# A change to a kernel

A Trainium2 kernel in Tile. Each change is traced through the code before it is run; then its result is given, and at the end why.

## The inputs

From the reference program:

~~~python
kernel_name = 'mk_conv_preact_d4_conv_nchw16_f64d04'
~~~

The reference program's inputs, by name, type and shape:

~~~text
x: float32 [16, 16, 256, 256]
L0_conv_weight: float32 [16, 16, 3, 3]
L1_conv_filter_w: float32 [16, 16, 5]
L2_conv_ty: float32 [1, 256]
L2_conv_tx: float32 [1, 256]
L2_conv_weights_pole1: complex64 [16, 16, 4]
L2_conv_weights_pole2: complex64 [16, 16, 4]
L2_conv_weights_residue: complex64 [16, 16, 4, 4]
L3_conv_weight_int8: float32 [16, 16, 3, 3]
L3_conv_scale_weight: float32 [16]
L3_conv_bias: float32 [16]
~~~

## The kernel

This version passes the check below. Parts that the changes do not touch are left out, as marked.

~~~python
from contextlib import ExitStack
import numpy as np
import concourse.bass as bass
import concourse.tile as tile
from concourse import bass_isa, mybir
from concourse._compat import with_exitstack
F32 = mybir.dt.float32
BF16 = mybir.dt.bfloat16
AF = mybir.ActivationFunctionType
ALU = mybir.AluOpType
AX = mybir.AxisListType
PSUM = bass.MemoryType.PSUM
DRAM = bass.MemoryType.DRAM
P = 128
C = 16
S = 8
R = 32
RC = 8
N = 256
NX = 129
NP = 4
KP = C * NP
ROUND = 12582912.0
TWO_PI = float(np.float32(2.0 * np.pi))
BELOW_TWO_PI = 6.283185
# ... lines 26 to 31 left out
    def cos(a, b):
        return np.cos(2.0 * np.pi * (np.outer(a, b) % N) / N)
    def sin(a, b):
        return np.sin(2.0 * np.pi * (np.outer(a, b) % N) / N)
# ... lines 36 to 81 left out
    at, where, cols = 0, {}, []
# ... lines 83 to 90 left out
CONST, ROWS, WHERE = constants()
def bc(ap, axis, count):
    ap = ap.unsqueeze(axis)
    shape = list(ap.shape)
    shape[axis] = count
    return ap.to_broadcast(shape)
@with_exitstack
def layers(ctx, tc, x, w0, w1, w3, sw, bias, ty, tx, p1a, p1b, p1c, p2a, p2b, p2c, resa, resb,
           const, rows, out):
    nc = tc.nc
    B = x.shape[0]
    BK = B * C
    BG = 4
    dram = ctx.enter_context(tc.tile_pool(name="dram", bufs=1, space=DRAM))
    x2d = [dram.tile([C, N, N], F32, tag=f"x2d{b}", name=f"x2d{b}") for b in range(B)]
    x3d = [dram.tile([C, N, N], F32, tag=f"x3d{b}", name=f"x3d{b}") for b in range(B)]
    alphad = dram.tile([N, 2, 2, 8, B // BG, NX, BG], F32, tag="alphad", name="alphad")
    mixd = dram.tile([N // 2, 4, C, 2, 2, B, 32], F32, tag="mixd", name="mixd")
    keep = ctx.enter_context(tc.tile_pool(name="keep", bufs=1))
    small = ctx.enter_context(tc.tile_pool(name="small", bufs=4))
    def table(pool, name):
        at, n = WHERE[name]
        t = pool.tile([P, n], F32, tag=f"c_{name}", name=f"c_{name}")
        nc.sync.dma_start(t, const[:, at : at + n])
        return t
    def tt(eng, o, a, b, op):
        eng.tensor_tensor(o, a, b, op)
    V, Q = nc.vector, nc.gpsimd
    MUL, ADD, SUB = ALU.mult, ALU.add, ALU.subtract
    strip = table(keep, "strip").rearrange("p (m s) -> p m s", s=S)
    bc2 = keep.tile([P, B, 8, 2], F32, tag="bc2", name="bc2")
    so = keep.tile([P, 1], F32, tag="so", name="so")
    bi = keep.tile([P, 1], F32, tag="bi", name="bi")
    nc.sync.dma_start(so, sw)
    nc.sync.dma_start(bi, bias)
    def rsqrt(pool, dst, var, shape):
        s = pool.tile(shape, F32, tag="rs_s", name="rs_s")
        r = pool.tile(shape, F32, tag="rs_r", name="rs_r")
        nc.scalar.activation(s, var, AF.Sqrt)
        V.reciprocal(r, s)
        tt(V, r, r, var, MUL)
        tt(V, r, r, s, ADD)
        V.tensor_scalar(r, r, 0.5, None, MUL)
        V.reciprocal(dst, r)
    def strip_weights(pool, src, taps, dtype, name, parts):
        raw = pool.tile([P, taps, C], F32, tag=f"{name}r", name=f"{name}r")
        nc.sync.dma_start(raw, src)
        n = sum(c for _, _, c, _ in parts)
        w = pool.tile([P, n, P], dtype, tag=name, name=name)
        for to, frm, count, m in parts:
            for i in range(count):
                tt(Q, w[:, to + i, :].rearrange("p (o s) -> p o s", s=S), bc(raw[:, frm + i, :], 2, S),
                   bc(strip[:, m, :], 1, C), MUL)
        return w
    def taps3x3(w, flip):
        taps = []
        for dy in (0, -1, 1):
            for dx in (0, -1, 1):
                ky, kx = (1 - dy, 1 - dx) if flip else (1 + dy, 1 + dx)
                far = None if dy == 0 else w[:, (9 if dy < 0 else 12) + kx, :]
                taps.append((dy, dx, w[:, 3 * ky + kx, :], far))
        return taps
    def conv(psum, v, taps, done):
        for t in range(R // 2):
            ps = psum.tile([P, 2, N], F32, tag="ps_c", name="ps_c")
# ... lines 156 to 168 left out
    def by_strip(d):
        return d.rearrange("c (s r) w -> (c s) r w", s=S)
    SL = 32
    CH = 4
    SC = SL // CH
    W1 = 264
    U = N + 3
    def by_slot(d, r, s0, n):
        return d.rearrange("c (y s r) w -> (c y) s r w", y=2, r=4)[:, s0 : s0 + n, r, :]
    quads = [slice(32 * r, 32 * r + 32) for r in range(4)]
    halves = [slice(0, 64), slice(64, 128)]
    with ExitStack() as es:
        wp = es.enter_context(tc.tile_pool(name="a_w", bufs=1))
        xp = es.enter_context(tc.tile_pool(name="a_x", bufs=2 * CH))
        op = es.enter_context(tc.tile_pool(name="a_o", bufs=3))
        sp = es.enter_context(tc.tile_pool(name="a_s", bufs=2))
        cp = es.enter_context(tc.tile_pool(name="a_c", bufs=4))
        ps_0 = es.enter_context(tc.tile_pool(name="a_ps_0", bufs=3, space=PSUM))
        ps_1 = es.enter_context(tc.tile_pool(name="a_ps_1", bufs=2, space=PSUM))
        ps_s = es.enter_context(tc.tile_pool(name="a_ps_s", bufs=1, space=PSUM))
        group, first, ones = table(wp, "group4"), table(wp, "first"), table(wp, "ones")
        wt0 = wp.tile([P, 12, 64], F32, tag="wt0", name="wt0")
        nc.sync.dma_start(wt0, w0)
        wt1 = wp.tile([P, 6 * 64], F32, tag="wt1", name="wt1")
        nc.sync.dma_start(wt1, w1)
        va, vb = (wp.tile([P, SL, N + 2], F32, tag=k, name=k) for k in ("va", "vb"))
        v1 = wp.tile([P, (SL + 1) * W1 + 8], F32, tag="v1", name="v1")
# ... lines 196 to 198 left out
        def cell(n, name):
            return cp.tile([P, n], F32, tag=name, name=name)
        class Chain:
            def __init__(self):
                self.mv = cell(6, "mv")
                self.m3 = self.mv.rearrange("p (k m) -> p k m", m=2)
                Q.memset(self.mv, 0.0)
            def take(self, k, st, pads=None):
                mv = self.m3[:, k, :]
                V.bn_aggr(mv, st.rearrange("p a b -> p (a b)"))
                if pads is not None:
                    f = U / N
                    d, e = cell(1, "pd"), cell(1, "pe")
                    Q.tensor_scalar(d, mv[:, 0:1], pads, None, SUB)
                    tt(Q, e, d, d, MUL)
                    Q.tensor_scalar(mv[:, 0:1], d, f, pads, MUL, ADD)
                    Q.tensor_scalar(e, e, 1.0 - f, mv[:, 1:2], MUL, ADD)
                    Q.tensor_scalar(mv[:, 1:2], e, f, None, MUL)
            def means(self):
                ps = ps_s.tile([P, 16], F32, tag="ps_gn", name="ps_gn")
                nc.tensor.matmul(ps[:, 0:6], lhsT=group, rhs=self.mv, start=True, stop=True)
                gm = self.gm = cell(6, "gm")
                V.tensor_copy(gm, ps[:, 0:6])
                self.g3 = gm.rearrange("p (k m) -> p k m", m=2)
                self.d, self.nm = cell(3, "gd"), cell(3, "nm")
                tt(Q, self.d, self.m3[:, :, 0], self.g3[:, :, 0], SUB)
                tt(Q, self.d, self.d, self.d, MUL)
                Q.tensor_scalar(self.nm, self.g3[:, :, 0], -1.0, None, MUL)
            def spreads(self):
                ps = ps_s.tile([P, 16], F32, tag="ps_gn", name="ps_gn2")
                nc.tensor.matmul(ps[:, 0:3], lhsT=group, rhs=self.d, start=True, stop=True)
                self.var, self.s = cell(3, "gv"), cell(3, "sq")
                V.scalar_tensor_tensor(self.var, ps[:, 0:3], 1e-5, self.g3[:, :, 1], ADD, ADD)
                nc.scalar.activation(self.s, self.var, AF.Sqrt)
            def roots(self):
                r, self.rs, self.bias = cell(3, "rr"), cell(3, "rs"), cell(1, "bi")
                V.reciprocal(r, self.s)
                tt(V, r, r, self.var, MUL)
                tt(V, r, r, self.s, ADD)
                V.tensor_scalar(r, r, 0.5, None, MUL)
                V.reciprocal(self.rs, r)
                tt(V, self.bias, self.nm[:, 0:1], self.rs[:, 0:1], MUL)
            def select(self):
                rn = cell(2, "rn")
                Q.tensor_copy(rn[:, 0:1], self.rs[:, 2:3])
                Q.tensor_scalar(rn[:, 1:2], self.nm[:, 2:3], 2.0, None, MUL)
                self.sel = cp.tile([P, 8, 2], F32, tag="sel", name="sel")
                tt(Q, self.sel, bc(rn, 1, 8), bc(first, 2, 2), MUL)
            def to_all(self, b):
                ps = ps_s.tile([P, 16], F32, tag="ps_gn", name="ps_b")
                nc.tensor.matmul(ps, lhsT=ones, rhs=self.sel.rearrange("p a b -> p (a b)"), start=True, stop=True)
                V.tensor_copy(bc2[:, b, :, :].rearrange("p a b -> p (a b)"), ps)
        class Sample:
            pass
        def new_sample(b):
            o = Sample()
            o.b, o.xt, o.outs = b, [None] * CH, []
            o.st0, o.st1 = (sp.tile([P, SL // 2, 6], F32, tag=k, name=f"{k}_{b}") for k in ("st0", "st1"))
            return o
        def load(o, c):
            o.xt[c] = xp.tile([P, SC, N], F32, tag="xt", name=f"xt{o.b}_{c}")
            for r in range(4):
                nc.sync.dma_start(o.xt[c][quads[r]], by_slot(x[o.b], r, SC * c, SC))
        def see(o, c, part):
            for t in range(2 * part, 2 * part + 2):
                V.bn_stats(o.st0[:, SC // 2 * c + t, :], o.xt[c][:, 2 * t : 2 * t + 2, :].rearrange("p a b -> p (a b)"))
        def windows(o, g, c):
            def act(rows_, slots, src):
                scale, bias = g.rs[rows_, 0:1], g.bias[rows_]
                nc.scalar.activation(va[rows_, slots, 1 : 1 + N], src, AF.Identity, bias=bias, scale=scale)
                for to, frm in ((0, N - 1), (1 + N, 0)):
                    Q.tensor_scalar(va[rows_, slots, to : to + 1], src[:, :, frm : frm + 1], scale, bias, MUL, ADD)
# ... lines 271 to 275 left out
            yield
            n = SC if c + 1 < CH else SC - 1
            act(q3, slice(s0 + 1, s0 + 1 + n), o.xt[c][q3, 0:n, :])
            yield
            nc.sync.dma_start(vb[32:96, s0 : s0 + SC, :], va[32:96, s0 : s0 + SC, :])
            lo = max(s0, 1)
            for q_ in (quads[0], q3):
                nc.sync.dma_start(vb[q_, lo - 1 : s0 + SC - 1, :], va[q_, lo : s0 + SC, :])
                if c == 0:
                    nc.sync.dma_start(vb[q_, SL - 1 : SL, :], va[q_, 0:1, :])
            yield
        def layer0(o, t):
            ps = ps_0.tile([P, 2, N], F32, tag="ps_0", name="ps_0")
            for j in range(3):
                for h, (v, edge) in enumerate(((va, 0), (vb, SL - 1))):
# ... lines 291 to 293 left out
                    for k, (lo, hi, w) in enumerate(work):
                        nc.tensor.matmul(ps[halves[h], lo:hi, :], lhsT=wt0[:, w, :],
                                         rhs=v[:, 2 * t + lo : 2 * t + hi, j : j + N],
                                         start=j == 0 and k == 0, stop=j == 2 and hi == 2)
            k = 2 * t % SC
            xr = o.xt[2 * t // SC][:, k : k + 2, :]
            tt(V, xr, xr, ps, ADD)
            V.bn_stats(o.st1[:, t, :], xr.rearrange("p a b -> p (a b)"))
        def scaled(o, g):
            o.g = g
            o.w1 = sp.tile([P, 6 * 64], F32, tag="w1s", name="w1s")
            Q.tensor_scalar(o.w1, wt1, g.rs[:, 1:2], None, MUL)
            tt(Q, o.w1[:, 0:P], o.w1[:, 0:P], eye, ADD)
        def skewed(o, c, r, on_v=False):
            q_ = quads[r]
            to = v1s[q_, SC * c : SC * c + SC, 7 - r : 7 - r + N]
            if on_v:
                V.tensor_scalar(to, o.xt[c][q_], o.g.nm[q_, 1:2], None, ADD)
            else:
                nc.scalar.activation(to, o.xt[c][q_], AF.Identity, bias=o.g.nm[q_, 1:2])
            if c + 1 == CH and r == 3:
                Q.tensor_copy(v1s[0:64, SL, :], v1s[0:64, 0, :])
        def layer1(o, t):
            ps = ps_1.tile([P, 2, 512], F32, tag="ps_1", name="ps_1")
            for k in range(2):
                s = 2 * t + k
                before, after = (s - 1, 128) if s else (SL - 1, 192), (s + 1, 256 if s + 1 < SL else 320)
                for first_, pair in ((True, ((s, 4, 0), (s, 4, 64))),
                                     (False, ((before[0], 0, before[1]), (after[0], 8, after[1])))):
                    for h, (at, shift, w) in enumerate(pair):
                        lo = at * W1 + shift
                        nc.tensor.matmul(ps[halves[h], k, 0:U], lhsT=o.w1[:, w : w + 64], rhs=v1[:, lo : lo + U],
                                         start=first_, stop=not first_)
            k = 2 * t % SC
            if k == 0:
                o.outs.append(op.tile([P, SC, U], F32, tag="x2s", name="x2s"))
            to, mu = o.outs[-1][:, k : k + 2, :], o.g.g3[:, 1, 0:1]
            if t < T // 2 - 1:
                nc.scalar.activation(to, ps[:, :, 0:U], AF.Identity, bias=mu)
            else:
                V.tensor_scalar(to, ps[:, :, 0:U], mu, None, ADD)
        def leave(o, c):
            for r in range(4):
                q_ = quads[r]
                for lo, n in ((0, 3 - r), (U - r, r)):
                    if n:
                        Q.tensor_copy(o.outs[c][q_, :, lo : lo + n], bc(bc(o.g.g3[q_, 1, 0], 1, SC), 2, n))
            for r in range(4):
                Q.dma_start(by_slot(x2d[o.b], r, SC * c, SC), o.outs[c][quads[r], :, 3 - r : 3 - r + N])
            if c == 0:
                o.st2 = sp.tile([P, SL, 6], F32, tag="st2", name=f"st2_{o.b}")
        def leave_stats(o, slots):
            for s_ in slots:
                if s_ < SL:
                    V.bn_stats(o.st2[:, s_, :], o.outs[s_ // SC][:, s_ % SC, :])
        es.enter_context(tc.manual_schedule(engines={
            mybir.EngineType.PE, mybir.EngineType.DVE, mybir.EngineType.Activation, mybir.EngineType.Pool}))
        T = SL // 2
        LAG = 5
        def half0(b):
            past = samples[b - 1] if b else None
            older = samples[b - 2] if b > 1 else None
            nxt = new_sample(b + 1) if b + 1 < B else None
            samples.append(nxt)
            for t in range(T):
                layer0(samples[b], t)
                if past:
                    for k in range(4 * t // 3, min(4 * (t + 1) // 3, 16)):
                        skewed(past, k // 4, k % 4)
                if older and t < LAG:
                    leave_stats(older, range(2 * (T - LAG + t), 2 * (T - LAG + t) + 2))
                if nxt:
                    if t in (4, 7, 10, 13):
                        load(nxt, (t - 4) // 3)
                    if t > 7 and (t - 8) % 3 < 2:
                        see(nxt, (t - 8) // 3, (t - 8) % 3)
        def half1(b):
            o = samples[b] if b < B else None
            past = samples[b - 1] if b else None
            nxt = samples[b + 1] if b + 1 < B else None
            older = samples[b - 2] if b > 1 else None
            g = Chain()
            w = (step for c in range(CH) for step in windows(nxt, g, c)) if nxt else iter(())
            for t in range(T):
                if past:
# ... lines 379 to 383 left out
                if t == 0:
                    if o:
                        g.take(1, o.st1)
                    if older:
                        g.take(2, older.st2, older.g.g3[:, 1, 0:1])
                if nxt and 1 <= t < 3:
                    see(nxt, CH - 1, t - 1)
                if nxt and t == 3:
                    g.take(0, nxt.st0)
                if t == 4:
# ... lines 394 to 396 left out
                if t == 6:
                    g.roots()
                if t == 13 and o:
                    scaled(o, g)
                if t > 6:
                    next(w, None)
                    next(w, None)
                if older and t == 10:
                    g.select()
                if older and t == 12:
                    g.to_all(b - 2)
        samples = [new_sample(0)]
# ... lines 409 to 418 left out
        for c in range(CH):
            for _ in windows(samples[0], g, c):
                pass
        for b in range(B):
            half0(b)
# ... lines 424 to 437 left out
    late = ctx.enter_context(tc.tile_pool(name="late", bufs=1))
    gall = late.tile([P, B, P], F32, tag="gall", name="gall")
    def over_step(pool, t, name):
        d = pool.tile([P, 2], F32, tag=f"d_{name}", name=f"d_{name}")
        nc.sync.dma_start(d, t[:, 0:2].to_broadcast([P, 2]))
        r = pool.tile([P, 1], F32, tag=f"r_{name}", name=f"r_{name}")
        tt(V, r, d[:, 1:2], d[:, 0:1], SUB)
        V.tensor_scalar(r, r, float(N), None, MUL)
        V.reciprocal(r, r)
        return r
    FC = 8
    HC = 2
    new = lambda pool, shape, name: pool.tile([P, *shape], F32, tag=name, name=name)
    between = ExitStack()
    late2 = between.enter_context(tc.tile_pool(name="late2", bufs=1))
    t2 = new(late2, [HC, C, NX, 2], "t2")
    wy = new(late2, [N], "wy")
    pyr, pyi, py2 = (new(late2, [HC, C], k) for k in ("pyr", "pyi", "py2"))
    mod, alone, imag, real = (table(late2, k) for k in ("mod", "alone", "imag", "real"))
    blocks = [slice(k * P // 4, (k + 1) * P // 4) for k in range(4)]
    def sums_over_q(pool, psum):
        turn, turn_q = table(pool, "turn"), table(pool, "turn_q")
        vi = table(pool, "vi").rearrange("p (v i) -> p v i", v=2)
        wx = new(pool, [NX], "wx")
        for w, t, lo, n in ((wy, ty, 0, N), (wx, tx, 2 * N, NX)):
            rs = over_step(pool, t, f"c{lo}")
            for v in range(2):
                nc.sync.dma_start(w[64 * v : 64 * v + 64],
                                  rows[:, lo + v * n : lo + (v + 1) * n].to_broadcast([64, n]))
            V.tensor_scalar(w, w, rs, TWO_PI, MUL, MUL)
        pxr, pxi, px2 = (new(pool, [HC, C], k) for k in ("pxr", "pxi", "px2"))
        cf = new(pool, [HC * C, 4, NP], "cf")
        for k, at in enumerate(blocks):
            nc.sync.dma_start(pyr[at], p1c[0])
# ... lines 472 to 474 left out
        for v in range(2):
            nc.sync.dma_start(cf[64 * v : 64 * v + 64].rearrange("p n m q -> p (n m q)"), resb)
        yield
        for t, k in ((pyi, 0), (pxi, 0)):
            V.tensor_scalar(t, t, turn[:, k : k + 1], None, MUL)
# ... lines 480 to 482 left out
        V.tensor_scalar(pxr, pxr, turn[:, 3:4], None, MUL)
        tt(Q, cf, cf, bc(bc(turn_q, 1, HC * C), 3, NP), MUL)
        yield
        KQ = 4
        for h in range(HC):
            for k0 in range(0, C, KQ):
                e, g = new(pool, [KQ, NX], "qe"), new(pool, [KQ, NX], "qg")
                of = lambda c: bc(c[:, h, k0 : k0 + KQ], 2, NX)
                tt(Q, e, bc(wx, 1, KQ), of(pxi), SUB)
                nc.scalar.activation(g, e, AF.Square)
                tt(Q, g, g, of(px2), ADD)
                yield
                V.reciprocal(g, g)
                yield
                V.scalar_tensor_tensor(e, e, turn[:, 2:3], of(pxr), MUL, ADD)
                tt(V, e, e, g, MUL)
                w = new(pool, [2 * KQ, 2, 8, 8], "qw")
                c0 = h * C + k0
                for v in range(2):
                    tt(Q, w[:, :, v], bc(cf[:, c0 : c0 + KQ].rearrange("p n (m r) q -> p (n m) (r q)", m=2), 3, 8),
                       bc(bc(vi[:, v], 1, 8), 1, 2 * KQ), MUL)
                yield
                for k in range(KQ):
                    ps = psum.tile([P, 512], F32, tag="ps_a", name="ps_t")
                    for m in range(2):
                        nc.tensor.matmul(ps[:, m * NX : (m + 1) * NX], start=m == 0, stop=m == 1, rhs=e[:, k],
                                         lhsT=w[:, 2 * k + m].rearrange("p v r i -> p (v r i)"), skip_group_check=True)
                    nc.scalar.copy(t2[:, h, k0 + k].rearrange("p x r -> p r x"),
                                   ps[:, 0 : 2 * NX].rearrange("p (r x) -> p r x", r=2))
                    if k % 2:
                        yield
        a = new(pool, [HC, C], "qa")
        Q.tensor_copy(a, t2[:, :, :, 0, 0])
        Q.tensor_scalar(t2[:, :, :, 0, 0], t2[:, :, :, 0, 1], -1.0, None, MUL)
        Q.tensor_copy(t2[:, :, :, 0, 1], a)
        yield
    with ExitStack() as es:
        wp = es.enter_context(tc.tile_pool(name="b_w", bufs=1))
        ps_y = es.enter_context(tc.tile_pool(name="b_ps_y", bufs=3, space=PSUM))
        ps_a = es.enter_context(tc.tile_pool(name="b_ps_a", bufs=3, space=PSUM))
        ps_d = es.enter_context(tc.tile_pool(name="b_ps_d", bufs=2, space=PSUM))
# ... lines 524 to 526 left out
        hats = [wp.tile([P, 2, C, 2, KP], F32, tag=f"hat{m}", name=f"hat{m}") for m in range(2)]
        rt = wp.tile([P, C, 2, KP], F32, tag="rt", name="rt")
        xp = es.enter_context(tc.tile_pool(name="b_x", bufs=4))
        up = es.enter_context(tc.tile_pool(name="b_u", bufs=3))
        yp = es.enter_context(tc.tile_pool(name="b_y", bufs=3))
        ap_ = es.enter_context(tc.tile_pool(name="b_a", bufs=3))
        with ExitStack() as tmp:
            tp = tmp.enter_context(tc.tile_pool(name="b_t", bufs=1))
            full = table(tp, "full").rearrange("p (h m f) -> p h m f", m=2, h=2)
            nat, diag = table(tp, "nat"), table(tp, "diag")
            for m, (t, pole) in enumerate(((ty, p1b), (tx, p2b))):
                rs = over_step(tp, t, f"b{m}")
                w = tp.tile([P, 2], F32, tag=f"wn{m}", name=f"wn{m}")
                V.tensor_scalar(w, nat, rs, TWO_PI, MUL, MUL)
                pr, pi, h = (tp.tile([P, C * KP], F32, tag=k, name=f"{k}{m}") for k in ("pr", "pi", "h"))
                nc.sync.dma_start(pr, pole[0:1, :].to_broadcast([P, C * KP]))
                nc.sync.dma_start(pi, pole[1:2, :].to_broadcast([P, C * KP]))
                re, im, nre = (tp.tile([P, 2, C * KP], F32, tag=k, name=f"{k}{m}") for k in
                               ("re", "im", "nre"))
                nw = tp.tile([P, 2], F32, tag=f"nw{m}", name=f"nw{m}")
                V.tensor_scalar(nw, w, -1.0, None, MUL)
                tt(Q, h, pr, pr, MUL)
                for o in range(2):
                    e, g = (tp.tile([P, C * KP], F32, tag=f"{k}{o}", name=f"{k}{m}{o}") for k in ("e", "g"))
# ... lines 551 to 557 left out
                for o in range(2):
                    for i in range(0, C, 8):
                        cols = slice(i * KP, (i + 8) * KP)
                        for r, parts_ in enumerate(((re, im), (im, nre))):
                            ps = ps_y.tile([P, 8, KP], F32, tag="ps_y", name="ps_hat")
                            for k, v_ in enumerate(parts_):
                                nc.tensor.matmul(ps.rearrange("p i k -> p (i k)"), lhsT=full[:, o, k],
                                                 rhs=v_[:, o, cols], start=k == 0, stop=k == 1)
                            nc.scalar.copy(hats[m][:, o, i : i + 8, r, :], ps)
            res = tp.tile([P, 2, C, NP], F32, tag="res", name="res")
            for r in range(2):
                for h in range(2):
                    nc.sync.dma_start(res[h * KP : (h + 1) * KP, r], resa[r])
            for r in range(2):
                tt(V, rt[:, :, r, :].rearrange("p i (k q) -> p i k q", q=NP), bc(res[:, r], 2, C),
                   bc(bc(diag, 1, C), 3, NP), MUL)
        lp = es.enter_context(tc.tile_pool(name="b_l", bufs=2))
        cp = es.enter_context(tc.tile_pool(name="b_c", bufs=2 * BG))
        gp = es.enter_context(tc.tile_pool(name="b_g", bufs=2))
        qp = es.enter_context(tc.tile_pool(name="b_q", bufs=1))
        rows2 = alphad.rearrange("(p s) h r i q x b -> p s h r i q (x b)", s=2)
        es.enter_context(tc.manual_schedule(engines={mybir.EngineType.PE}))
        def quarters(b, g):
            xt = xp.tile([P, 2, 2, N], F32, tag="xt", name="xt")
            nc.sync.dma_start(xt, x2d[b].rearrange("c (h p) w -> p c h w", p=P)[:, 2 * g : 2 * g + 2])
            u = up.tile([P, 2, 2, N], F32, tag="u", name="u")
            V.scalar_tensor_tensor(u[:, 0], xt[:, :, 0, :], bc2[:, b, g, 1:2], xt[:, :, 1, :], ADD, ADD)
            tt(Q, u[:, 1], xt[:, :, 0, :], xt[:, :, 1, :], SUB)
            qd = up.tile([P, 2, 2, 2, P], F32, tag="qd", name="qd")
            for c, op_ in enumerate((ADD, SUB)):
                tt(V, qd[:, c], u[:, :, :, 0:P], u[:, :, :, P:N], op_)
            return qd
        def forth(b, i, v):
            y = yp.tile([P, 2, 3 * P], F32, tag="y", name="y")
            for c in range(2):
                ps = ps_y.tile([P, 512], F32, tag="ps_y", name="ps_y")
                to = ps[:, 0 : 2 * P].rearrange("p (r a f) -> p r a f", r=2, a=2)
                for a in range(2):
                    nc.tensor.matmul(to[:, :, a, :], lhsT=v[:, c, a, i % 2, :], start=a == 0, stop=a == 1,
                                     rhs=y1[:, a].rearrange("p (r f) -> p r f", r=2))
                for a in range(2):
                    nc.tensor.matmul(ps[:, 2 * P : 3 * P], lhsT=v[:, c, a, i % 2, :], start=False, stop=a == 1,
                                     rhs=hats[0][:, a, i].rearrange("p r k -> p (r k)"), skip_group_check=True)
                nc.scalar.activation(y[:, c, :], ps[:, 0 : 3 * P], AF.Copy, scale=bc2[:, b, i // 2, 0:1])
            return y
        def across(b, i, y, al, acc):
            sums = []
            for part, f in ((0, x1), (1, x2)):
                ps = ps_a.tile([P, 512], F32, tag="ps_a", name="ps_a")
                for c, (lo, hi) in enumerate(((0, 65), (65, NX))):
                    nc.tensor.matmul(ps[:, 0 : 2 * NX].rearrange("p (r x) -> p r x", r=2)[:, :, lo:hi],
                                     lhsT=y[:, c, part * P : (part + 1) * P], start=c == 0, stop=c == 1,
                                     rhs=f[:, 2 * lo : 2 * hi].rearrange("p (r x) -> p r x", r=2))
                sums.append(ps[:, 0 : 2 * NX])
            pc = ap_.tile([P, 2 * NX], F32, tag="pc", name="pc")
            nc.scalar.copy(pc, sums[0])
            flat = lambda t: t.rearrange("p r x -> p (r x)")
            V.scalar_tensor_tensor(flat(al[:, 0, :, :, b % BG]), sums[1], not0, pc, MUL, ADD)
# ... lines 616 to 620 left out
            ps = ps_d.tile([P, P], F32, tag="ps_d", name="ps_d")
            for c in range(2):
                nc.tensor.matmul(ps, lhsT=y[:, c, 2 * P :], start=c == 0, stop=c == 1,
                                 rhs=hats[1][:, c, i].rearrange("p r k -> p (r k)"))
            to = acc if i == 0 else gp.tile([P, 2, 2, KP], F32, tag="prod", name="prod")
            tt(V, to, bc(ps.rearrange("p (r k) -> p r k", r=2), 1, 2), bc(rt[:, i], 2, 2), MUL)
            if i:
                tt(Q, acc, acc, to, ADD)
        def project(b, acc):
            pt = gp.tile([P, 2, KP], F32, tag="pt", name="pt")
            qt = gp.tile([P, 2, KP], F32, tag="qt", name="qt")
            tt(V, pt[:, 0, :], acc[:, 0, 0, :], acc[:, 1, 1, :], SUB)
            tt(V, pt[:, 1, :], acc[:, 0, 1, :], acc[:, 1, 0, :], ADD)
            V.tensor_scalar(qt[:, 0, :], pt[:, 1, :], -1.0, None, MUL)
            V.tensor_copy(qt[:, 1, :], pt[:, 0, :])
            ps = ps_d.tile([P, P], F32, tag="ps_d", name="ps_g")
            for w, t in ((m1, pt), (m2, qt)):
                nc.tensor.matmul(ps, lhsT=w, rhs=t.rearrange("p r k -> p (r k)"), start=w is m1, stop=w is m2)
            V.tensor_copy(gall[:, b, :], ps)
        before, accs, due = None, [], []
        aside = sums_over_q(qp, ps_a)
        order = [(b0 + b, i) for b0 in range(0, B, BG) for i in range(0, C, 2) for b in range(BG)]
        for n, (b, i0) in enumerate(order):
            v = quarters(b, i0 // 2)
            if b % BG == 0:
                als = [lp.tile([P, 2, 2, NX, BG], F32, tag=f"al{k}", name=f"al{k}") for k in range(2)]
            if i0 == 0:
                accs.append(cp.tile([P, 2, 2, KP], F32, tag="acc", name="acc"))
            for k in range(2):
                y = forth(b, i0 + k, v)
                if due:
                    project(*due.pop())
                if before:
                    across(*before)
                    if before[1] == C - 1:
                        due.append((before[0], before[-1]))
                before = (b, i0 + k, y, als[k], accs[b])
            if n > 7 and n % 2:
                next(aside, None)
        across(*before)
        project(B - 1, before[-1])
        for _ in aside:
            pass
    with ExitStack() as es:
        ps_s = es.enter_context(tc.tile_pool(name="c_ps_s", bufs=2, space=PSUM))
        ps_m = es.enter_context(tc.tile_pool(name="c_ps_m", bufs=4, space=PSUM))
        zp = es.enter_context(tc.tile_pool(name="c_z", bufs=1))
        fp = es.enter_context(tc.tile_pool(name="c_f", bufs=2))
        lp = es.enter_context(tc.tile_pool(name="c_l", bufs=2))
        sp = es.enter_context(tc.tile_pool(name="c_s", bufs=2))
        gp = es.enter_context(tc.tile_pool(name="c_g", bufs=3))
        op = es.enter_context(tc.tile_pool(name="c_o", bufs=3))
        NF = N // 4
        FB = 4 * B // BG
        def poles(e8):
            af = afs[e8] = new(fp, [HC, 2, C, FC], "af")
            e, g = new(fp, [HC, C, FC], "ae"), new(fp, [HC, C, FC], "ag")
            for h in range(HC):
                tt(V, e[:, h], bc(wy[:, FC * e8 : FC * e8 + FC], 1, C), bc(pyi[:, h], 2, FC), SUB)
            yield
            tt(V, g, e, e, MUL)
            yield
            tt(V, g, g, bc(py2, 3, FC), ADD)
            yield
            V.reciprocal(g, g)
            yield
            for k, at in enumerate(blocks):
                tt(V, af[at, :, 1 - k % 2], e[at], g[at], MUL)
                yield
                tt(V, af[at, :, k % 2], g[at], bc(pyr, 3, FC)[at], MUL)
                yield
        KC = 8
        afs, lss, sks = {}, {}, {}
        def masked(n, k0):
            if n == NF:
                return
            ls = []
            for h in range(HC):
                l = new(lp, [KC, 4, 2, 8], f"l{h}")
                for r in range(2):
                    a = afs[n // 2][:, h, r, k0 : k0 + KC, n % 2 * 4 : n % 2 * 4 + 4]
                    tt(Q, l[:, :, :, r], bc(a, 3, 8), bc(bc(mod, 1, 4), 1, KC), MUL)
                ls.append(l.rearrange("p k f r i -> p k (f r i)"))
            lss[n, k0] = ls
        def system(n):
            sk = sks[n] = new(sp, [NX, 2 * C], "sk")
            for k0 in range(0, C, KC):
                masked(*((n, KC) if k0 == 0 else (n + 1, 0)))
                ls = lss.pop((n, k0))
                for k in range(k0, k0 + KC, 2):
                    ps = ps_s.tile([P, 2, 512], F32, tag="ps_s", name="ps_s")
                    for d in range(2):
                        for h in range(HC):
                            nc.tensor.matmul(ps[64 * h : 64 * h + 64, d, 0 : 2 * NX], lhsT=ls[h][:, k + d - k0],
                                             rhs=t2[:, h, k + d].rearrange("p x r -> p (x r)"), start=True, stop=True)
                        if d:
                            copy = V.tensor_copy if n == 0 and k % 4 else nc.scalar.copy
                            copy(sk[:, :, 2 * k : 2 * k + 4].rearrange("p x (k r) -> p x k r", r=2),
                                 ps[:, :, 0 : 2 * NX].rearrange("p k (x r) -> p x k r", r=2))
                        yield
        PX = 32
        GX = 8
        def load(n, h, f, to):
            rows_ = slice(64 * h + 16 * f, 64 * h + 16 * f + 16)
            nc.sync.dma_start(zs[n % 2][rows_, 4 * to : 4 * to + 4].rearrange("p q x b -> p (q x b)"),
                              alphad[4 * n + f, h].rearrange("r i q x b -> (r i) (q x b)"))
        def leave(n, p_):
            nc.sync.dma_start(mixd[2 * n + p_].rearrange("t k r u b g -> (t k r) (u b g)"),
                              obs[n][:, p_].rearrange("p u b g -> p (u b g)"))
        es.enter_context(tc.manual_schedule(engines={
            mybir.EngineType.PE, mybir.EngineType.DVE, mybir.EngineType.Activation, mybir.EngineType.Pool}))
        zs = [new(zp, [FB, NX, BG], f"z{k}") for k in range(2)]
        V.memset(zs[0], 0.0)
        Q.memset(zs[1], 0.0)
        for h in range(HC):
            for f in range(4):
                for to in ((0, 1) if f < 2 else (f,)):
                    load(0, h, f, to)
        for e8 in range(2):
            for _ in poles(e8):
                pass
        masked(0, 0)
        for to in range(2):
            block = zs[0][:, 4 * to : 4 * to + 4]
            V.tensor_scalar(block, block, alone[:, to : to + 1], None, MUL)
        for _ in system(0):
            pass
        def moves(n, at):
            if n and at in (2, 5):
                leave(n - 1, at // 3)
            if n == 1 and at == 0:
                Q.memset(zs[0][:, 0:8], 0.0)
            if n + 1 < NF and at % 3 == 1 and at < 24:
                part = at // 3
                h, f = part % 2, part // 2
                V.memset(zs[(n + 1) % 2][64 * h : 64 * h + 64, 4 * f, 0, 0:1], 0.0)
                load(n + 1, h, f, f)
        obs = {}
        coming = iter(())
        for n in range(NF):
            z, sk = zs[n % 2], sks.pop(n)
            steps = system(n + 1) if n + 1 < NF else iter(())
            ob = obs[n] = new(op, [2, 2, B, PX], "ob")
            def product(to, x_):
                nc.tensor.matmul(to, lhsT=sk[:, x_], rhs=z[:, :, x_], start=True, stop=True)
            for at in range(PX):
                if at % GX == 0:
                    ps = ps_m.tile([P, GX, 4 * B], F32, tag="ps_m", name="ps_m")
                if at == PX // 2 and n % 2 == 0 and n // 2 + 2 < NF // 2:
                    coming = poles(n // 2 + 2)
                moves(n, at)
                for a in range(4):
                    product(ps[32 * a : 32 * a + 32, at % GX], 1 + PX * a + at)
                if at % GX == GX - 1:
                    v = ps.rearrange("p g (n s b) -> p g n s b", n=2, s=2)
                    other = gp.tile([P, GX, 2, B], F32, tag="other", name="other")
                    nc.scalar.copy(other, v[:, :, :, 1])
                    for u, op_ in enumerate((ADD, SUB)):
                        tt(V, ob[:, :, u, :, at - GX + 1 : at + 1].rearrange("p n b g -> p g n b"), v[:, :, :, 0], other, op_)
                if at == GX:
                    first = slice(0, 32)
                    pe = ps_m.tile([P, GX, 4 * B], F32, tag="ps_m", name="ps_e")
                    product(pe[first, 0], 0)
                    alone_ = gp.tile([P, 2, 2, B], F32, tag="alone_", name="alone_")
                    V.tensor_copy(alone_[first], pe[first, 0].rearrange("p (n s b) -> p n s b", n=2, s=2))
                    for u, (op_, new_, old) in enumerate(((ADD, imag, real), (SUB, real, imag))):
                        e = gp.tile([P, 2, B], F32, tag=f"e{u}", name=f"e{u}")
                        to = ob[first, :, u, :, 0]
                        tt(Q, e[first], alone_[first, :, 0], alone_[first, :, 1], op_)
                        Q.tensor_scalar(e[first], e[first], new_[first], None, MUL)
                        Q.tensor_scalar(to, to, old[first], None, MUL)
                        tt(Q, to, to, e[first], ADD)
                if at % 2:
                    next(steps, None)
                if at % 4 == 2:
                    next(coming, None)
            for _ in steps:
                pass
        for p_ in range(2):
            leave(NF - 1, p_)
    between.close()
    last_ = ctx.enter_context(tc.tile_pool(name="last", bufs=1))
    mv3 = last_.tile([P, BK, 2], F32, tag="mv3", name="mv3")
    mx3 = last_.tile([P, BK], F32, tag="mx3", name="mx3")
    mn3 = last_.tile([P, BK], F32, tag="mn3", name="mn3")
    a3 = last_.tile([P, B], F32, tag="a3", name="a3")
    b3 = last_.tile([P, B], F32, tag="b3", name="b3")
    with ExitStack() as es:
        wp = es.enter_context(tc.tile_pool(name="d_w", bufs=1))
        ps_f = es.enter_context(tc.tile_pool(name="d_ps_f", bufs=2, space=PSUM))
        ps_z = es.enter_context(tc.tile_pool(name="d_ps_z", bufs=3, space=PSUM))
        ps_o = es.enter_context(tc.tile_pool(name="d_ps_o", bufs=3, space=PSUM))
# ... lines 813 to 815 left out
        exps = [wp.tile([P, C, 2, P], F32, tag=f"exp{m}", name=f"exp{m}") for m in range(2)]
        op = es.enter_context(tc.tile_pool(name="d_o", bufs=3))
        with ExitStack() as tmp:
            tp = tmp.enter_context(tc.tile_pool(name="d_t", bufs=1))
            quarter, sign = table(tp, "quarter"), table(tp, "sign")
            for m, (t, pole) in enumerate(((ty, p1a), (tx, p2a))):
                tb = tp.tile([P, N], F32, tag="tb", name=f"tb{m}")
                nc.sync.dma_start(tb, t[:, :].to_broadcast([P, N]))
                pr, pi = (tp.tile([P, C], F32, tag=k, name=f"{k}{m}") for k in ("dpr", "dpi"))
# ... lines 825 to 829 left out
                a, u = (tp.tile([P, C, N], F32, tag=k, name=f"{k}{m}") for k in ("da", "du"))
                ex = tp.tile([P, C, N], F32, tag="dex", name=f"dex{m}")
                tt(V, a, bc(tb, 1, C), bc(pr, 2, N), MUL)
                nc.scalar.activation(ex, a, AF.Exp)
                tt(V, u, bc(tb, 1, C), bc(pi, 2, N), MUL)
                V.tensor_scalar(u, u, quarter, None, ADD)
                V.tensor_scalar(a, u, ROUND, ROUND, ADD, SUB)
# ... lines 837 to 843 left out
        fp = es.enter_context(tc.tile_pool(name="d_f", bufs=3))
        tp = es.enter_context(tc.tile_pool(name="d_zt", bufs=5))
        zp = es.enter_context(tc.tile_pool(name="d_z", bufs=3))
        xp = es.enter_context(tc.tile_pool(name="d_x", bufs=4))
        BD = 8
        cells = [(a, c) for a in range(2) for c in range(2)]
        def along_y(b, k, ot):
            ps = ps_z.tile([P, 2, 2, P], F32, tag="ps_z", name="ps_z")
            for a, c in cells:
                for t in range(4):
                    r, half = t // 2, t % 2
                    nc.tensor.matmul(ps[32 * t : 32 * t + 32, a, c, :], lhsT=ot[:, a, k % 2, 2 * c + half, r, b % BD],
                                     rhs=inv[:, a, r], start=True, stop=True)
            zt = tp.tile([P, 2, 2, P], F32, tag="zt", name="zt")
            nc.scalar.copy(zt, ps)
            return zt
        def along_x(b, k, zt, fs, xt):
            ps = ps_o.tile([P, 2, 2, P], F32, tag="ps_o", name="ps_o")
            for a, c in cells:
                nc.tensor.matmul(ps[:, a, c, :], lhsT=zt[:, a, c, :], rhs=last[:, c, :], start=True, stop=False)
                nc.tensor.matmul(ps[:, a, c, :], lhsT=fs[:, k % 2, a, :], rhs=exps[1][:, k, c, :], start=False, stop=True)
            rq = zp.tile([P, 2, 2, P], F32, tag="rq", name="rq")
            nc.scalar.copy(rq, ps)
            w = zp.tile([P, 2, 2, P], F32, tag="w", name="w")
            for h, op_ in enumerate((ADD, SUB)):
                tt(Q, w[:, h], rq[:, 0], rq[:, 1], op_)
            o = zp.tile([P, 2, 2, P], F32, tag="o", name="o")
# ... lines 871 to 876 left out
            st = small.tile([P, 6], F32, tag="st3", name="st3")
# ... lines 878 to 882 left out
        with tc.manual_schedule(engines={mybir.EngineType.PE}):
            before = []
            for k, b in [(k, b) for k in range(0, C, 2) for b in range(B)]:
                if b % BD == 0:
                    ot = op.tile([P, 2, 2, 4, 2, BD, 32], F32, tag="ot", name="ot")
# ... lines 888 to 895 left out
                xt = xp.tile([P, 2, 2, N], F32, tag="xt3", name="xt3")
                nc.sync.dma_start(xt, x2d[b][k : k + 2].rearrange("c (h p) w -> p c h w", p=P))
                fs = fp.tile([P, 2, 2, P], F32, tag="fs", name="fs")
                ps = ps_f.tile([P, 512], F32, tag="ps_f", name="ps_f")
                nc.tensor.matmul(ps, lhsT=gall[:, b, :], start=True, stop=True,
                                 rhs=exps[0][:, k : k + 2].rearrange("p k a y -> p (k a y)"))
                nc.scalar.copy(fs.rearrange("p k a y -> p (k a y)"), ps)
                now = [(b, k_, along_y(b, k_, ot), fs, xt) for k_ in (k, k + 1)]
                for args in before:
# ... lines 905 to 908 left out
        tp = es.enter_context(tc.tile_pool(name="d_e", bufs=1))
        G2 = BK // 2
        new = lambda shape, name: tp.tile(shape, F32, tag=name, name=name)
        ps = ps_f.tile([P, 512], F32, tag="ps_f", name="ps_avg")
        nc.tensor.matmul(ps[:, 0 : 2 * BK], lhsT=mean, rhs=mv3.rearrange("p n m -> p (n m)"),
                         start=True, stop=True)
        avg = new([P, G2, 2, 2], "avg")
        V.tensor_copy(avg.rearrange("p g c m -> p (g c m)"), ps[:, 0 : 2 * BK])
        gm, gv, d = new([P, G2], "gm3"), new([P, G2], "gv3"), new([P, G2, 2], "d3")
        tt(V, gm, avg[:, :, 0, 0], avg[:, :, 1, 0], ADD)
        V.tensor_scalar(gm, gm, 0.5, None, MUL)
        pair = lambda t: t.rearrange("p (g c) -> p g c", c=2)
        tt(V, d, mv3.rearrange("p (g c) m -> p g c m", c=2)[:, :, :, 0], bc(gm, 2, 2), SUB)
        tt(V, d, d, d, MUL)
        ps = ps_f.tile([P, 512], F32, tag="ps_f", name="ps_var")
        nc.tensor.matmul(ps[:, 0:BK], lhsT=mean, rhs=d.rearrange("p g c -> p (g c)"), start=True, stop=True)
        tt(V, d, avg[:, :, :, 1], pair(ps[:, 0:BK]), ADD)
        tt(V, gv, d[:, :, 0], d[:, :, 1], ADD)
        V.tensor_scalar(gv, gv, 0.5, 1e-5, MUL, ADD)
        rstd = new([P, G2], "rstd3")
        rsqrt(tp, rstd, gv, [P, G2])
        far = new([P, G2, 2], "far3")
        tt(V, far, pair(mx3), bc(gm, 2, 2), SUB)
        tt(V, d, bc(gm, 2, 2), pair(mn3), SUB)
        tt(V, far, far, d, ALU.max)
        tt(V, far, far, bc(rstd, 2, 2), MUL)
        top, top_all, inv_scale = new([P, 1], "top"), new([P, 1], "top_all"), new([P, 1], "inv_scale")
        V.tensor_reduce(top, far.rearrange("p g c -> p (g c)"), AX.X, ALU.max)
        Q.partition_all_reduce(top_all, top, P, bass_isa.ReduceOp.max)
        V.tensor_scalar(top_all, top_all, 1.0 / 128.0, None, MUL)
        V.reciprocal(inv_scale, top_all)
        tt(V, so, so, top_all, MUL)
        sc, sh = new([P, B, 8], "sc3"), new([P, B, 8], "sh3")
        by_b = lambda t: t.rearrange("p (b g) -> p b g", b=B)
        V.tensor_scalar(sc, by_b(rstd), inv_scale, None, MUL)
        tt(V, sh, sc, by_b(gm), MUL)
        V.tensor_scalar(sh, sh, -1.0, None, MUL)
        pick = new([P, B, 8, 2], "pick3")
        for src, to in ((sc, a3), (sh, b3)):
            tt(V, pick, bc(src, 3, 2), bc(chan.rearrange("p (g c) -> p g c", c=2), 1, B), MUL)
            V.tensor_reduce(to, pick, AX.XY, ADD)
    with ExitStack() as es:
        wp = es.enter_context(tc.tile_pool(name="e_w", bufs=1))
        xp = es.enter_context(tc.tile_pool(name="e_x", bufs=3))
        up = es.enter_context(tc.tile_pool(name="e_u", bufs=3))
        rp = es.enter_context(tc.tile_pool(name="e_r", bufs=4))
        ps_c = es.enter_context(tc.tile_pool(name="e_ps", bufs=6, space=PSUM))
        wt = strip_weights(wp, w3, 9, BF16, "wt3", [(0, 0, 9, 0), (9, 0, 3, 3), (12, 6, 3, 4)])
        taps = taps3x3(wt, False)
        qs = [wp.tile([P, R, 260], BF16, tag=f"q{k}", name=f"q{k}") for k in range(2)]
# ... lines 959 to 961 left out
        for b in range(B):
            xt = xp.tile([P, R, N], F32, tag="xt4", name=f"xt4_{b}")
            q = qs[b % 2]
            for r in range(0, R, RC):
                rr = slice(r, r + RC)
                nc.sync.dma_start(xt[:, rr, :], by_strip(x3d[b])[:, rr, :])
                u = up.tile([P, RC, N], F32, tag="u", name="u")
# ... lines 969 to 971 left out
            def done(t, ps):
                o = rp.tile([P, 2, N], F32, tag="o", name="o")
                nc.scalar.activation(o, ps, AF.Identity, bias=bi, scale=so)
                xr = xt[:, 2 * t : 2 * t + 2, :]
                tt(V, xr, xr, o, ADD)
                if (2 * t + 2) % RC == 0:
                    rr = slice(2 * t + 2 - RC, 2 * t + 2)
                    Q.dma_start(by_strip(out[b])[:, rr, :], xt[:, rr, :])
            conv(ps_c, q, taps, done)
def laid_out(inputs):
    def parts(a, *axes):
        v = np.ascontiguousarray(a).view(np.float32).reshape(*a.shape, 2)
        return v.transpose(v.ndim - 1, *axes)
    def per_strip(a):
        return np.repeat(np.ascontiguousarray(a).reshape(C, -1), S, axis=0)
    def halves(a):
        a = a.reshape(*a.shape[:2], 2, 8, *a.shape[3:]).swapaxes(2, 3)
        return a.reshape(2, -1, *a.shape[3:])
    def placed(outs, taps):
        w = np.zeros((4, C, 2, len(outs), C, 2), np.float32)
        for row, q, to, tap, pairs in taps:
            for y, z in pairs:
                w[q, :, y, outs.index(to), :, z] = tap
        return w.reshape(P, -1)
    def by_q(a):
        part = lambda o, m: np.stack([a[r if o == m else 1 - r] for r in range(2)], 3)
        a = np.stack([np.stack([part(o, m) for m in range(2)], 3) for o in range(2)])
        return a.reshape(2 * a.shape[1], -1)
    own, other = ((0, 0), (1, 1)), ((0, 1), (1, 0))
    w0, cols = inputs["L0_conv_weight"].transpose(1, 2, 3, 0), []
    for outs, start, edge in (((0, 1), -1, -1), ((2, 3), 1, 4)):
        for at_edge in (own, other):
            for dx in (-1, 0, 1):
                cols.append(placed(outs, [(r, r % 4, to, w0[:, 1 + to - r, 1 - dx], at_edge if r == edge else own)
                                          for r in range(start, start + 4) for to in outs if abs(r - to) < 2]))
    conv0 = np.stack(cols, 1)
# ... lines 1008 to 1038 left out
def kernel(**inputs):
    import concourse.bacc as bacc
    from concourse.bass_utils import run_bass_kernel_spmd
    nc = bacc.Bacc("TRN2", target_bir_lowering=False, num_devices=1)
    given = laid_out({k: np.asarray(v) for k, v in inputs.items()})
    arrays = {f"in_{k}_dram": v for k, v in given.items()}
    args = [nc.dram_tensor(k, v.shape, F32, kind="ExternalInput").ap() for k, v in arrays.items()]
    out = nc.dram_tensor("out_0_dram", given["x"].shape, F32, kind="ExternalOutput").ap()
    with tile.TileContext(nc) as tc:
        layers(tc, *args, out)
    r = run_bass_kernel_spmd(nc, [arrays], core_ids=[0])
    return r.results[0]["out_0_dram"]
~~~

## The check

Each version is built for the chip and then run in the instruction-level simulator with its race detector on. The run must end, and the outputs must be finite and agree with the reference within bounds. A version can fail by a data race, a semaphore race, a deadlock, NaN or inf, wrong values, a read of memory that it has not written, or a refusal by the build. The simulator fills memory that was never written with NaN and refuses most reads of bytes that still belong to an earlier tile. Tile gives a tile its slot at its first write; tiles of one tag take their slots in the order in which the code first writes them, while other ready work may be reordered; a deadlock over slots is found when the kernel is built.

## Change 1, to the kernel above

~~~diff
--- before.py
+++ after.py
@@ -667,14 +667,15 @@
         zp = es.enter_context(tc.tile_pool(name="c_z", bufs=1))
         fp = es.enter_context(tc.tile_pool(name="c_f", bufs=2))
         lp = es.enter_context(tc.tile_pool(name="c_l", bufs=2))
-        sp = es.enter_context(tc.tile_pool(name="c_s", bufs=2))
+        sp = es.enter_context(tc.tile_pool(name="c_s", bufs=4))
         gp = es.enter_context(tc.tile_pool(name="c_g", bufs=3))
-        op = es.enter_context(tc.tile_pool(name="c_o", bufs=3))
+        op = es.enter_context(tc.tile_pool(name="c_o", bufs=2))
+        ep = es.enter_context(tc.tile_pool(name="c_e", bufs=1))
         NF = N // 4
         FB = 4 * B // BG
         def poles(e8):
             af = afs[e8] = new(fp, [HC, 2, C, FC], "af")
-            e, g = new(fp, [HC, C, FC], "ae"), new(fp, [HC, C, FC], "ag")
+            e, g = new(ep, [HC, C, FC], "ae"), new(ep, [HC, C, FC], "ag")
             for h in range(HC):
                 tt(V, e[:, h], bc(wy[:, FC * e8 : FC * e8 + FC], 1, C), bc(pyi[:, h], 2, FC), SUB)
             yield
@@ -689,35 +690,39 @@
                 yield
                 tt(V, af[at, :, k % 2], g[at], bc(pyr, 3, FC)[at], MUL)
                 yield
-        KC = 8
+        KC = 4
+        NE = N // FC
         afs, lss, sks = {}, {}, {}
-        def masked(n, k0):
-            if n == NF:
+        def masked(e8, k0):
+            if e8 == NE:
                 return
             ls = []
             for h in range(HC):
-                l = new(lp, [KC, 4, 2, 8], f"l{h}")
+                l = new(lp, [KC, FC, 2, 8], f"l{h}")
                 for r in range(2):
-                    a = afs[n // 2][:, h, r, k0 : k0 + KC, n % 2 * 4 : n % 2 * 4 + 4]
-                    tt(Q, l[:, :, :, r], bc(a, 3, 8), bc(bc(mod, 1, 4), 1, KC), MUL)
+                    a = afs[e8][:, h, r, k0 : k0 + KC]
+                    tt(Q, l[:, :, :, r], bc(a, 3, 8), bc(bc(mod, 1, FC), 1, KC), MUL)
                 ls.append(l.rearrange("p k f r i -> p k (f r i)"))
-            lss[n, k0] = ls
-        def system(n):
-            sk = sks[n] = new(sp, [NX, 2 * C], "sk")
+            lss[e8, k0] = ls
+        def system(e8):
+            for n in range(2):
+                sks[2 * e8 + n] = new(sp, [NX, 2 * C], "sk")
             for k0 in range(0, C, KC):
-                masked(*((n, KC) if k0 == 0 else (n + 1, 0)))
-                ls = lss.pop((n, k0))
+                masked(*((e8, k0 + KC) if k0 + KC < C else (e8 + 1, 0)))
+                ls = lss.pop((e8, k0))
                 for k in range(k0, k0 + KC, 2):
-                    ps = ps_s.tile([P, 2, 512], F32, tag="ps_s", name="ps_s")
-                    for d in range(2):
-                        for h in range(HC):
-                            nc.tensor.matmul(ps[64 * h : 64 * h + 64, d, 0 : 2 * NX], lhsT=ls[h][:, k + d - k0],
+                    for h in range(HC):
+                        ps = ps_s.tile([P, 2, 512], F32, tag="ps_s", name="ps_s")
+                        for d in range(2):
+                            nc.tensor.matmul(ps[:, d, 0 : 2 * NX], lhsT=ls[h][:, k + d - k0],
                                              rhs=t2[:, h, k + d].rearrange("p x r -> p (x r)"), start=True, stop=True)
-                        if d:
-                            copy = V.tensor_copy if n == 0 and k % 4 else nc.scalar.copy
-                            copy(sk[:, :, 2 * k : 2 * k + 4].rearrange("p x (k r) -> p x k r", r=2),
-                                 ps[:, :, 0 : 2 * NX].rearrange("p k (x r) -> p x k r", r=2))
-                        yield
+                            if d:
+                                for n in range(2):
+                                    copy = V.tensor_copy if e8 == 0 and n else nc.scalar.copy
+                                    copy(sks[2 * e8 + n][64 * h : 64 * h + 64, :, 2 * k : 2 * k + 4]
+                                         .rearrange("p x (k r) -> p x k r", r=2),
+                                         ps[64 * n : 64 * n + 64, :, 0 : 2 * NX].rearrange("p k (x r) -> p x k r", r=2))
+                            yield
         PX = 32
         GX = 8
         def load(n, h, f, to):
@@ -759,14 +764,16 @@
         coming = iter(())
         for n in range(NF):
             z, sk = zs[n % 2], sks.pop(n)
-            steps = system(n + 1) if n + 1 < NF else iter(())
+            if n % 2 == 0:
+                steps = system(n // 2 + 1) if n + 2 < NF else iter(())
+                next(steps, None)
             ob = obs[n] = new(op, [2, 2, B, PX], "ob")
             def product(to, x_):
                 nc.tensor.matmul(to, lhsT=sk[:, x_], rhs=z[:, :, x_], start=True, stop=True)
             for at in range(PX):
                 if at % GX == 0:
                     ps = ps_m.tile([P, GX, 4 * B], F32, tag="ps_m", name="ps_m")
-                if at == PX // 2 and n % 2 == 0 and n // 2 + 2 < NF // 2:
+                if at == 0 and n % 2 and n // 2 + 2 < NE:
                     coming = poles(n // 2 + 2)
                 moves(n, at)
                 for a in range(4):
@@ -794,8 +801,9 @@
                     next(steps, None)
                 if at % 4 == 2:
                     next(coming, None)
-            for _ in steps:
-                pass
+            if n % 2:
+                for _ in steps:
+                    pass
         for p_ in range(2):
             leave(NF - 1, p_)
     between.close()
~~~

### Trace

1. The diff, hunk by hunk.
 - Pools: `c_s` (tag `sk`) goes from 2 to 4 slots, `c_o` (`ob`) from 3 to 2. A new pool `c_e` with one slot takes `ae` and `ag`; `af` stays in `c_f` with 2.
 - `masked`/`system`: they now work per `e8` (two values of `n`). `KC` becomes 4, `l` is `[4, 8, 2, 8]`, each matmul writes all 128 partitions of `ps_s`, and the evacuation copies go from 64-partition halves into `sks[2*e8+n]`.
 - Main loop, start: `steps = system(n // 2 + 1)` on even `n`, with one immediate `next`.
 - Main loop, poles: `coming = poles(n // 2 + 2)` moves to `at == 0` of odd `n`.
 - Main loop, end: `steps` is drained only on odd `n`.

2. Space. `load` writes `4 * to` up to `to = 3`, and `FB = 4 * B // BG = B`, so `B = 16`.
 - Held from outside: `t2` 33024, `wy` 1024, `pyr/pyi/py2` 384, `gall` 8192, `bc2` 1024, and about 312 for the small tables, `so`, `bi` and `st3`. That is 43960 bytes.
 - Phase pools: `sk` 4 x 16512 = 66048; `zs` 2 x 33024 = 66048; `af` 2 x 2048 = 4096; `ae`, `ag` 2048; `l0`, `l1` 2 x 2 x 2048 = 8192; `ob` 2 x 8192 = 16384; `other` 3072, `alone_` 768, `e0/e1` 768. That is 167424.
 - The sum is 211384. The Trainium skill's SBUF page gives about 208 KiB usable on trn2, so the printed tiles fit with a little over 1 KB left. The widths of the small tables are inferred from their uses, since `constants` is partly left out.

3. PSUM shapes. `ps_s` is `[P, 2, 512]` fp32, two banks, 2 slots; `ps_m` is 8 x 64 x 4 = 2048 bytes, one bank, 4 slots. That makes 8 banks, unchanged. Each matmul writes 258 columns into one bank from column 0, with `start=True, stop=True`. `lhsT` is 8 x 2 x 8 = 128 columns, so M = 128. The write covers all four quadrants, and nothing in that bank is accumulating. Legal.

4. Does the copy carry the right half? The flattened column order is `(f r i)`, `f` from 0 to 7. Columns 0 to 63 are `f` 0..3, i.e. `n = 0` of the pair; columns 64 to 127 are `f` 4..7. Then `ps[64 * n : ...]` to `sks[2*e8+n][64*h : ...]` puts partition `64h + 16f + 8r + i`, the layout the old code made with `ps[64 * h ...]`. Source and destination starts differ when `n != h`, but each is a 64-partition range starting at 0 or 64, with one input operand. The values match.

5. Slots of `sk`. `system(e8)` fills two tiles while two are being consumed: four slots. `sks.pop(n)` for `n = 2` needs `system(1)` complete; the drain at `n = 1` does that. `ob` with two slots: `ob[n]` is first written at `at = 7` and needs the DMAs of `ob[n-2]`, issued by `leave(n-2, ...)` in trip `n-1` at `at` 2 and 5. They precede it, so no cycle forms. `ae`/`ag` with one slot: `poles(e8+1)` starts two trips after the last, which finishes by then.

6. Schedule of `system`. The `yield` sits inside `for d`, so each `k0` gives 2 `k` x 2 `h` x 2 `d` = 8 yields; four `k0` blocks give 32. The nexts are 1 at the start of even `n`, 16 in that trip (odd `at`), then 16 in the odd trip, 33 in all, so it ends just in time. The block `k0 = 12` begins at the 25th next. Numbers 2 to 17 fall in `n = 0` and 18 to 33 in `n = 1`, so the 25th is the eighth of `n = 1`, at `at = 15`.

7. What does that block read? At `k0 = 12`, `masked(*((e8, k0 + KC) if k0 + KC < C else (e8 + 1, 0)))` calls `masked(2, 0)`, and its line `a = afs[e8][:, h, r, k0 : k0 + KC]` reads `afs[2]`. Has `poles(2)` written it by then?

8. Schedule of `poles`. It is created at `n = 1`, `at = 0`, and advanced at `at % 4 == 2`: 2, 6, 10, 14, 18 and on. Next 1 (`at = 2`) makes the `af` object and writes `e`; next 2 writes `g = e*e`; next 3 adds `py2`; next 4 (`at = 14`) does the reciprocal. The first write to `af`, `tt(V, af[at, :, 1 - k % 2], e[at], g[at], MUL)`, is next 5, at `at = 18`. The eight `af` writes are nexts 5 to 12; four come in `n = 1` (18, 22, 26, 30) and four in `n = 2` (2, 6, 10, 14).

9. So the Pool multiply for `masked(2, 0)` is traced at `at = 15`, three positions before `af` has any writer. The dictionary entry exists, so Python raises no `KeyError`, but the tile holds nothing. Can dependency tracking repair it? Dependencies follow the traced order, so a read ahead of the writes gains no wait on them; a later write would only be ordered after the read. Pool and DVE are both under `manual_schedule`, in program order.

10. Could an earlier call have produced `afs[2]`? Before the loop only `for e8 in range(2)` runs `poles(0)` and `poles(1)`. `masked(0, 0)` through `masked(1, 0)`, traced by `system(0)`, read those two. `masked(1, 4)`, `(1, 8)` and `(1, 12)` also read `afs[1]`. The first miss is therefore `masked(2, 0)`.

11. It repeats. At `n = 2`, the `next(steps, None)` right after `steps = system(2)` calls `masked(2, 4)` with only blocks `k = 0` and `1` of `af` written, partitions 0 to 63; partitions 64 to 127 are still unwritten. In the replaced code `poles(2)` started at `n = 0`, `at = 16` and completed at `n = 1`, `at = 30`, while `masked(4, 0)` came in `n = 2`. The doubled `system` brought its consumer a trip earlier while the producer was started half a trip later.

12. Forecast. Space (closed by the sum in step 2), the half-partition copies and the slots hold. The certain fault is `masked(2, 0)` reading `af` before its first write, on every schedule. An unwritten tile has no slot yet at that read, so it should surface as a read of memory never written, ahead of any NaN in the output.

Verdict before the run: it reads memory that it has not written, or goes out of bounds (chance of passing: 4 in 100).

### Result

The version read memory that it had not written, or went out of bounds.

~~~text
RuntimeError: Attempt to read data for sbuf tensor af_18465 (id: 1819) accessed memory that's potentially conflicting with
  - af_18057 (line 450, id: 1784)
~~~

## Trying a fix

Steps 7 to 9 found this fault: `af_18465` is likely `afs[2]`, read by `masked(2, 0)` unwritten, its bytes still belonging to `af_18057`, likely `afs[0]`. A repair must finish all twelve `poles` steps before `at == 15` of odd `n`; starting at even `n` does that.

~~~diff
--- before.py
+++ after.py
@@ -774,5 +774,5 @@
                 if at % GX == 0:
                     ps = ps_m.tile([P, GX, 4 * B], F32, tag="ps_m", name="ps_m")
-                if at == 0 and n % 2 and n // 2 + 2 < NE:
+                if at == 0 and n % 2 == 0 and n // 2 + 2 < NE:
                     coming = poles(n // 2 + 2)
                 moves(n, at)
~~~

Eight `poles` steps now fall in the even trip and four in the odd trip, the last at `at == 14`, one position before `masked` reads at 15. The first `af` write, at `at == 18` of the even trip, reuses a slot whose last reader was traced in the previous `system`. `ae` and `ag` stay sequential, and space is unchanged. The margin is one position, but program order guarantees it; a hidden second fault remains the main risk. Chance of passing: 91 in 100.

The patched version passed the check.

The run confirms that starting at even `n` clears the fault; it was not run on a chip. The patch cures the order. The later start of `poles` is given up, and 16 positions more of trip 0 are used than before the change. "A repair must finish all twelve" before 15 is too strong: the reader could move later instead. Keeping the odd start and advancing `coming` at positions 0 to 11 (not run) is another place.

## Why change 1 failed

The rule comes from the code and the message: a read needs its writer earlier in program order. Before the change the twelfth step of `poles(2)` was traced at position 30 of trip 1 and its first reader at position 17 of trip 2, and that order protected the line. A chip would be harmed by the failing order: Pool would multiply poles of another block (not run).

The trace in hindsight. The forecast was right, and for the real cause. Steps 6 to 9 decided it; the positions 15 and 18, the 32 yields and the twelve `next` calls all recount.

Step 10, "`masked(0, 0)` through `masked(1, 0)`, traced by `system(0)`": `masked(0, 0)` is called on its own line before; `system(0)` traces (0, 4), (0, 8), (0, 12) and (1, 0).

Step 12, "should surface as a read of memory never written": the message reports bytes conflicting with an earlier tile of the same tag.

The second fault, `masked(2, 4)` in step 11, is absent from the patched version: all eight `af` writes, two for each of the four blocks, are traced before `n = 2`. Step 2's total rests partly on table widths set in left-out lines; that the patched version ran shows that it fits.

To carry over. When a change moves a generator's start or alters how much work each step of its consumer covers, count both sides' `next` calls to the same loop position and check that each read comes after every write of the bytes it takes; here each `masked` call reads all four blocks, so the last write must come before the first read.
